# A change to a kernel

A Trainium2 kernel in raw Bass. Each change is traced through the code before it is run; then its result is given, and at the end why.

## The inputs

From the reference program:

~~~python
kernel_name = 'mk_vit_tower_cls_d1_tok_img768_r4_08d37b'
~~~

The reference program's inputs, by name, type and shape:

~~~text
x: float32 [16, 3, 96, 96]
cls_tok: float32 [1, 1, 192]
L0_tok_W: float32 [192, 768]
L0_tok_b: float32 [192]
L0_tok_ln_w: float32 [192]
L0_tok_ln_b: float32 [192]
L0_attn_down_W: float32 [192, 96]
L0_attn_down_b: float32 [96]
L0_attn_up_W: float32 [96, 192]
L0_attn_up_b: float32 [192]
L0_attn_f_in_W: float32 [96, 384]
L0_attn_f_conv_w: float32 [192, 4]
L0_attn_f_conv_b: float32 [192]
L0_attn_f_xproj_W: float32 [192, 56]
L0_attn_f_dt_W: float32 [24, 192]
L0_attn_f_dt_b: float32 [192]
L0_attn_f_A_log: float32 [192, 16]
L0_attn_f_D: float32 [192]
L0_attn_f_out_W: float32 [192, 96]
L0_attn_f_ln_g: float32 [96]
L0_attn_f_ln_b: float32 [96]
L0_attn_b_in_W: float32 [96, 384]
L0_attn_b_conv_w: float32 [192, 4]
L0_attn_b_conv_b: float32 [192]
L0_attn_b_xproj_W: float32 [192, 56]
L0_attn_b_dt_W: float32 [24, 192]
L0_attn_b_dt_b: float32 [192]
L0_attn_b_A_log: float32 [192, 16]
L0_attn_b_D: float32 [192]
L0_attn_b_out_W: float32 [192, 96]
L0_attn_b_ln_g: float32 [96]
L0_attn_b_ln_b: float32 [96]
L0_ffn_Wg: float32 [192, 8]
L0_ffn_W1: float32 [8, 192, 1024]
L0_ffn_W2: float32 [8, 512, 192]
~~~

## The kernel

This version passes the check below. Parts that the changes do not touch are left out, as marked.

~~~python
from contextlib import ExitStack
import numpy as np
import concourse.bass as bass
from concourse import mybir
ALU = mybir.AluOpType
ACT = mybir.ActivationFunctionType
AX = mybir.AxisListType
F32 = mybir.dt.float32
BF16 = mybir.dt.bfloat16
F16 = mybir.dt.float16
U32 = mybir.dt.uint32
P = 128
IMAGES, PATCH, SIDE = 16, 16, 6
SEQ = SIDE * SIDE + 1
N = IMAGES * SEQ
HALF = N // 2
TILES = -(-N // P)
NP_ = TILES * P
D = 192
DK = D // 2
PIX = 3 * PATCH * PATCH
PK = PIX // P
BN = 96
DI = 192
CH = 2 * DI
CC = CH // P
NS, TAPS, R = 16, 4, 24
E, TOP, H = 8, 2, 512
CAP = int(1.2 * N / E)
HC = H // P
KSLOTS = E * CAP
SLOTS = TOP * KSLOTS
EPS = 1e-5
SPLIT = 1024.0
QUADS = NS // 4
SEL = CC * NS
DT_BANK = (2, 0, 4)
DROP = 4096.0
C_W, C_B, C_DTB, C_D, C_A = 0, TAPS, TAPS + 1, TAPS + 2, TAPS + 3
CPAR = C_A + NS
R_TB, R_LW, R_UB, R_G = 0, D, 2 * D, 3 * D
RPAR = R_G + 2 * BN
W_DOWN, W_XS, W_Z, W_UP, W_G = 0, 2 * BN, 2 * BN + CH, 2 * BN + 2 * CH, 2 * BN + 2 * CH + D
W96 = W_G + 2 * E
K_PATCH, K_REV, K_CMP, K_BASE, K_TOK = np.cumsum([0, TILES, E, TILES * E, TILES]).tolist()
KCON = K_TOK + TILES
EXT = 3
XB, XC, XDT = 0, 2 * NS, 4 * NS
XROWS = XDT + 2 * R
def vit_mamba_moe(nc, a):
    with ExitStack() as ctx:
        def sb(name, shape, dt=F32):
            return ctx.enter_context(nc.sbuf_tensor(name, shape, dt))
        def sem(name):
            return ctx.enter_context(nc.semaphore(name))
# ... lines 56 to 58 left out
        rowp = sb("rowp", [P, RPAR])
# ... lines 60 to 65 left out
        outw = sb("outw", [P, CC, BN])
# ... lines 67 to 73 left out
        stats = sb("stats", [P, TILES, 2, 6])
        mv = sb("mv", [P, TILES, 2, 2])
        veps = sb("veps", [P, TILES, 2])
        halfpow = sb("halfpow", [P, TILES, 2])
        rst = sb("rst", [P, TILES, 2])
        h0 = sb("h0", [P, TILES, D])
# ... lines 80 to 106 left out
        yn = zn
# ... lines 108 to 140 left out
        ps = ctx.enter_context(nc.psum_tensor("ps", [P, 8, 512], F32))
        def halves(b):
            return ps[:, b:b + 2, 0:HALF]
        def split(ap):
            return ap.rearrange("p (s c) -> p s c", s=2)
        def img(ap, lo, hi):
            return ap.rearrange("p (i t) -> p i t", t=SEQ)[:, :, lo:hi]
# ... lines 148 to 158 left out
        s_v = sem("vector_chain")
        s_a = sem("scalar_chain")
        s_idle = sem("idle_operand_ready")
        s_var = sem("variance_ready")
# ... lines 163 to 188 left out
        s_lg = sem("log_done")
        s_relu = sem("relu_done")
        s_dt = sem("dt_ready")
        s_midc = sem("middle_part_of_C")
        s_loc = sem("low_part_of_C")
        s_du = sem("du_ready")
        s_aexp = sem("A_exponential")
        s_nA = sem("negA_ready")
        s_zero = sem("borders_zeroed")
        s_uD = sem("uD_ready")
        s_ysb = sem("y_copied")
        s_B = [sem(f"B_in_psum{i}") for i in range(2)]
        s_C = [sem(f"C_in_psum{i}") for i in range(2)]
        s_Bs = [sem(f"B_copied{i}") for i in range(2)]
        s_dA = [sem(f"dA_ready{i}") for i in range(2)]
        s_dbu = [sem(f"dBu_ready{i}") for i in range(4)]
        s_scan = [sem(f"scan_done{i}") for i in range(2)]
        s_hc = [sem(f"hC_ready{i}") for i in range(2)]
        s_acc = [sem(f"hC_summed{i}") for i in range(2)]
        s_gate = sem("y_gated")
        s_gr = sem("y_reversed")
        s_o = sem("mixer_out_in_psum")
        s_yc = sem("backward_centred")
        s_yb = sem("backward_scaled")
        s_yn = sem("mixer_normed")
        s_yt = sem("y_transposed")
        s_ytc = sem("yT_ready")
        s_up = sem("up_in_psum")
        s_x2 = sem("ffn_input_ready")
        s_xt = sem("ffn_input_transposed")
        s_xtc = sem("ffn_input_T_ready")
        s_lgp = sem("logits_in_psum")
        s_m = sem("score_gap_ready")
        s_em = sem("score_exp_ready")
        s_oh = sem("onehot_ready")
        s_pos = sem("positions_in_psum")
        s_disp = sem("dispatch_tiles")
        s_xh = sem("xhi_ready")
        s_xrr = sem("xrest_ready")
        s_xl = sem("xlo_ready")
        s_g = sem("gathered_in_psum")
        s_gc = [sem(f"gathered_copied{k}") for k in range(2)]
        s_w1 = [sem(f"up_weights{i}") for i in range(2)]
        s_w2 = [sem(f"down_weights{i}") for i in range(2)]
        s_hp = [sem(f"hidden_in_psum{i}") for i in range(2)]
# ... lines 234 to 249 left out
        def _(sp):
# ... lines 251 to 255 left out
            sp.dma_start(sel[:], a["sel"]).then_inc(s_sel, 16)
            sp.dma_start(outw[:], a["outw"]).then_inc(s_late, 16)
            sp.dma_start(tri[:], a["tri"]).then_inc(s_route, 16)
            sp.dma_start(ones[:], a["ones"]).then_inc(s_route, 16)
# ... lines 260 to 265 left out
            sp.dma_start(a["out"][N:, :].rearrange("(k c) d -> c k d", k=TOP), zrow[:].rearrange("c (k d) -> c k d", k=TOP)).then_inc(s_fill, 16)
            sp.wait_ge(s_var, 5)
            for t in range(TILES):
                rows = min(P, N - t * P)
                sp.dma_start(a["out"][t * P:t * P + rows, :], h0[0:rows, t, :]).then_inc(s_fill, 16)
            def load_up(e, slot, done):
                sp.wait_ge(s_hp[1], done)
                sp.dma_start(w1s[slot][:], a["W1"][bass.ds(e, 1)].rearrange("o p k h -> (o p) k h")).then_inc(s_w1[slot], 16)
            def load_down(e, slot, uses):
                sp.wait_ge(s_yec[slot], (uses + 1) * TOP)
                sp.dma_start(w2s[slot][:], a["W2"][bass.ds(e, 1)].rearrange("o p k h -> (o p) k h")).then_inc(s_w2[slot], 16)
# ... lines 277 to 285 left out
        def _(pool):
# ... lines 287 to 290 left out
            nc.gpsimd.memset(xlo[:, :, D:D + 1], 0.0).then_inc(s_ext, 1)
            def rstd(n, d=0):
                pool.wait_ge(s_var, n)
                nc.gpsimd.tensor_scalar(veps[:, :, d], mv[:, :, d, 1], EPS, None, ALU.add).then_inc(s_ve, 1)
                pool.wait_ge(s_ve, n)
                nc.gpsimd.tensor_tensor(rst[:, :, d], veps[:, :, d], halfpow[:, :, d], ALU.pow).then_inc(s_rs, 1)
            nc.gpsimd.memset(halfpow[:], -0.5).then_inc(s_hp5, 1)
            pool.wait_ge(s_hp5, 1)
            rstd(1)
            rstd(2)
            for c in range(CC):
                pool.wait_ge(s_u, c + 1)
                nc.gpsimd.tensor_scalar(uD[:, c, :], u[:, c, :], chanp[:, c, C_D:C_D + 1], None, ALU.mult).then_inc(s_uD, 1)
            pool.wait_ge(s_uD, CC)
            pool.wait_ge(s_midc, 1)
            nc.gpsimd.tensor_tensor(cparts[4 * NS:6 * NS, :], bcr[XC:XDT, :], cparts[2 * NS:4 * NS, :], ALU.subtract).then_inc(s_loc, 1)
            pool.wait_ge(s_loc, 1)
            def pool_quad(c, q):
                for i in range(4):
                    pool.wait_ge(s_Bs[i % 2], q * 2 + (c * 8 + i // 2 + 1))
                    nc.gpsimd.tensor_tensor(dBu[i], du[:, c, :], Bs[i % 2][:], ALU.mult).then_inc(s_dbu[i], 1)
            for i in range(4):
                pool.sem_inc(s_dbu[i], 1)
            for c in range(CC):
                pool.wait_ge(s_du, c + 1)
                if c == 0:
                    with pool.Fori(0, QUADS) as q:
                        pool_quad(c, q)
                    pool.wait_ge(s_lg, CC)
                    nc.gpsimd.memset(gR[:, :, N:], 0.0).then_inc(s_zero, 1)
                else:
                    with pool.Fori(0, QUADS - 1) as q:
                        pool_quad(c, q)
                    if c == 1:
                        pool.wait_ge(s_sz, CC)
                        pool.wait_ge(s_ysb, 1)
                        nc.gpsimd.tensor_tensor(g[:, 0, 0:N], ysb, sz[:, 0, :], ALU.mult).then_inc(s_gate, 1)
                    pool_quad(c, QUADS - 1)
            pool.wait_ge(s_ysb, 2)
            nc.gpsimd.tensor_tensor(g[:, 1, 0:N], ysb, sz[:, 1, :], ALU.mult).then_inc(s_gate, 1)
            nc.gpsimd.tensor_tensor(gR[:, 0, 0:N][:, ::-1], ysb, sz[:, 1, :], ALU.mult).then_inc(s_gate, 1)
            rstd(3, 1)
            rstd(4, 0)
            rstd(5)
            for i in range(2):
                pool.sem_inc(s_yfree[i], 1)
            pool.wait_ge(s_ic, 1)
            number = info[:].rearrange("c (b x) -> c b x", x=EXT)[:, :, 0]
            nc.gpsimd.tensor_scalar(empty[:], number, 0.0, None, ALU.is_equal).then_inc(s_dest, 1)
            nc.gpsimd.tensor_scalar(dest[:], number, SPLIT, -1.0, ALU.mult, ALU.add).then_inc(s_dest, 1)
            pool.wait_ge(s_dump, 16)
            pool.wait_ge(s_dest, 2)
            nc.gpsimd.tensor_tensor(empty[:], empty[:], dump[:], ALU.mult).then_inc(s_dest, 1)
            pool.wait_ge(s_dest, 3)
            nc.gpsimd.tensor_tensor(dest[:], dest[:], empty[:], ALU.add).then_inc(s_dest, 1)
            pool.wait_ge(s_dest, 4)
            nc.gpsimd.tensor_copy(destu[:], dest[:]).then_inc(s_dest, 1)
            pool.wait_ge(s_dest, 5)
            pool.wait_ge(s_fill, 16 * (TILES + 1))
            for e in range(E):
                if e > 0:
                    pool.wait_ge(s_yst[(e - 1) % 2], 16 * TOP * ((e - 1) // 2 + 1))
                    pool.sem_inc(s_yfree[(e - 1) % 2], 1)
                for k in range(TOP):
# ... lines 355 to 361 left out
        def _(act):
            chain = [0]
            def link(ins):
                chain[0] += 1
                ins.then_inc(s_a, 1)
                act.wait_ge(s_a, chain[0])
            for k in range(PK):
                act.dma_start(tokW[:, k, :], a["tokW"][:, k, :]).then_inc(s_px[k], 16)
            act.dma_start(rowp[:], a["rowp"].broadcast_to([P, RPAR])).then_inc(s_par, 16)
            act.dma_start(kcon[:], a["kcon"]).then_inc(s_par, 16)
            act.dma_start(w96[:], a["w96"]).then_inc(s_w96, 16)
# ... lines 373 to 376 left out
            act.wait_ge(s_zt, 3)
            nc.scalar.activation(znT[:, 512:1024], ps[0:DK, 6, :], ACT.Copy).then_inc(s_ztc, 1)
            nc.scalar.activation(znT[:, 1024:1280], ps[0:DK, 7, 0:256], ACT.Copy).then_inc(s_ztc, 1)
            act.wait_ge(s_hf, 1)
            nc.scalar.activation(hR[:], hF[:, ::-1], ACT.Copy).then_inc(s_hr, 1)
            act.wait_ge(s_hw, 1)
            for c in range(CC):
                act.wait_ge(s_xs, c + 1)
                link(nc.scalar.activation(split(xs[:, c, :]), halves(2 * c + 2), ACT.Copy))
                nc.scalar.activation(xc[:, c, :], xs[:, c, :], ACT.Identity, bias=halfw[:, c, TAPS:TAPS + 1],
                                     scale=halfw[:, c, TAPS - 1:TAPS]).then_inc(s_xc0, 1)
            for c in range(CC):
                act.wait_ge(s_xc, c + 1)
                nc.scalar.activation(th[:, c, :], xc[:, c, :], ACT.Tanh).then_inc(s_th, 1)
                act.wait_ge(s_zp, c + 1)
                nc.scalar.activation(split(sz[:, c, :]), halves(2 * c), ACT.Tanh, scale=0.5)
                nc.scalar.activation(split(zs[:, c, :]), halves(2 * c), ACT.Copy).then_inc(s_zth, 1)
            act.preload_act_table_set("natural_log_exp_and_others")
            nc.scalar.activation(negA[:].rearrange("p (c n) -> p c n", c=CC), chanp[:, :, C_A:C_A + NS], ACT.Exp).then_inc(s_aexp, 1)
            act.wait_ge(s_xp, 1)
            nc.scalar.activation(split(xdt[XDT:XROWS, :]), ps[XDT:XROWS, 6:8, 0:HALF], ACT.Copy).then_inc(s_xdt, 1)
            nc.scalar.activation(split(bparts[2 * NS:4 * NS, :]), ps[XB:XC, 6:8, 0:HALF], ACT.Copy).then_inc(s_hi, 1)
            nc.scalar.activation(split(cparts[0:2 * NS, :]), ps[XC:XDT, 6:8, 0:HALF], ACT.Copy).then_inc(s_hi, 1)
            def log1p_exp(c):
                act.wait_ge(s_ab, c + 1)
                link(nc.scalar.activation(ex[:, c, :], ab[:, c, :], ACT.Exp, scale=-1.0))
                nc.scalar.activation(lg[:, c, :], ex[:, c, :], ACT.Ln, bias=1.0).then_inc(s_lg, 1)
            for c in range(CC):
                act.wait_ge(s_dtp, c + 1)
                nc.scalar.activation(split(ab[:, c, :]), halves(DT_BANK[c]), ACT.Abs, bias=chanp[:, c, C_DTB:C_DTB + 1]).then_inc(s_ab, 1)
                if c == 0:
                    act.wait_ge(s_r1, 1)
                    nc.scalar.activation(bparts[0:2 * NS, :], bcr[XB:XC, :], ACT.Copy).then_inc(s_mid, 1)
                    log1p_exp(0)
            for c in range(1, CC):
# ... lines 412 to 414 left out
            def copy_b(slot, uses):
                act.wait_ge(s_B[slot], uses)
                nc.scalar.activation(split(Bs[slot][:]), halves(2), ACT.Copy).then_inc(s_Bs[slot], 1)
            def act_quad(c, q, copies, mid=None):
                for pair in range(2):
                    for i in range(2):
                        act.wait_ge(s_scan[i], q * 2 + (c * 8 + pair + 1))
                        nc.scalar.activation(img(dA[i][:], 1, SEQ), img(dt[:, c, :], 1, SEQ), ACT.Exp,
                                             scale=negA[:, bass.ds(q * 4 + (c * NS + 2 * pair + i), 1)]).then_inc(s_dA[i], 1)
                        if 2 * pair + i < copies:
                            act.wait_ge(s_dbu[2 * pair + i], q + (c * QUADS + 2))
                            copy_b(i, q * 2 + (c * 8 + pair + 2))
                    if pair == 0 and mid:
                        mid()
            def copy_y(c):
                for i in range(2):
                    act.wait_ge(s_acc[i], 8 * (c + 1) + 1)
                if c > 0:
                    act.wait_ge(s_gate, c)
                nc.scalar.activation(split(ysb), halves(0), ACT.Copy, scale=0.5).then_inc(s_ysb, 1)
            copy_b(0, 1)
            copy_b(1, 1)
            for c in range(CC):
                act.wait_ge(s_dt, c + 1)
                if c > 0:
                    act_quad(c, 0, 4, lambda: copy_y(c - 1))
                with act.Fori(min(c, 1), QUADS - (c == CC - 1)) as q:
                    act_quad(c, q, 4)
            act_quad(CC - 1, QUADS - 1, 2)
            act.preload_act_table_set("exp_and_others")
            act.wait_ge(s_rs, 3)
            act.wait_ge(s_yc, 1)
            for t in range(TILES):
                nc.scalar.activation(yn[:, t, BN:2 * BN], yn[:, t, BN:2 * BN], ACT.Copy, scale=rst[:, t, 1:2]).then_inc(s_yb, 1)
            act.wait_ge(s_yt, 4)
            nc.scalar.activation(yT[:, 0:512], ps[0:BN, 6, :], ACT.Identity, bias=bsum[:, 0:1]).then_inc(s_ytc, 1)
            act.wait_ge(s_yt, TILES)
            nc.scalar.activation(yT[:, 512:640], ps[0:BN, 7, 0:128], ACT.Identity, bias=bsum[:, 0:1]).then_inc(s_ytc, 1)
            act.wait_ge(s_xt, 3)
            nc.scalar.activation(xfT[:, 512:1024], ps[0:DK, 6, :], ACT.Copy).then_inc(s_xtc, 1)
            nc.scalar.activation(xfT[:, 1024:1280], ps[0:DK, 7, 0:256], ACT.Copy).then_inc(s_xtc, 1)
            nc.scalar.activation(xhi[:, :, 0:D], zn[:], ACT.Copy, scale=SPLIT).then_inc(s_xh, 1)
            act.wait_ge(s_m, 1)
            nc.scalar.activation(em[:], dm[:], ACT.Exp).then_inc(s_em, 1)
            act.wait_ge(s_xrr, 1)
            nc.scalar.activation(xlo[:, :, 0:D], xr[:], ACT.Copy).then_inc(s_xl, 1)
            for q in range(4):
                act.wait_ge(s_g, 2 * q + 1)
                cols = slice(q * SLOTS // 4, (q + 1) * SLOTS // 4)
                nc.scalar.activation(xgT[0:DK, 0, cols], ps[0:DK, 4 + 2 * (q % 2), 0:SLOTS // 4], ACT.Copy,
                                     scale=1.0 / SPLIT).then_inc(s_gc[0], 1)
            for i in range(2):
                act.sem_inc(s_yec[i], TOP)
            def gate_tanh(j, i):
                for s in range(2):
                    act.wait_ge(s_hp[s], j * 2 + (i + 1))
                    act.wait_ge(s_hg[s], j * 2 + (i + 1))
                    nc.scalar.activation(thg[s][:], ps[:, 2 * s:2 * s + 2, 2 * CAP:4 * CAP], ACT.Tanh,
                                         scale=0.5).then_inc(s_ht[s], 1)
            def copy_out(j, i):
                act.wait_ge(s_yfree[i], j + 1)
                for k in range(TOP):
                    act.wait_ge(s_ye[i], j * TOP + (TOP + k + 1))
                    nc.scalar.activation(ye[i][:, k, :], ps[0:CAP, 4 + 2 * k + i, 0:D], ACT.Copy,
                                         scale=info[:, bass.ds(j * (2 * EXT) + ((k * E + i) * EXT + 1 + k), 1)]).then_inc(s_yec[i], 1)
            gate_tanh(0, 0)
            act.wait_ge(s_info, 1)
            nc.scalar.activation(info[:], ps[0:CAP, 6, 0:TOP * E * EXT], ACT.Copy).then_inc(s_ic, 1)
            act.wait_ge(s_ic, 1)
            with act.Fori(0, E // 2 - 1) as j:
                gate_tanh(j, 1)
                copy_out(j, 0)
                gate_tanh(j + 1, 0)
                copy_out(j, 1)
            gate_tanh(E // 2 - 1, 1)
            copy_out(E // 2 - 1, 0)
            copy_out(E // 2 - 1, 1)
        @block.vector
        def _(dve):
            chain = [0]
            V = nc.vector
            V.memset(idle[:], 0.0).then_inc(s_idle, 1)
            def link(ins):
                chain[0] += 1
                ins.then_inc(s_v, 1)
                dve.wait_ge(s_v, chain[0])
            def step(ins):
                chain[0] += 1
                ins.then_inc(s_v, 1)
                return chain[0]
            def settle():
                dve.wait_ge(s_v, chain[0])
            def moments(cols, src, ready):
                for t in range(TILES):
                    ready(t)
                    for d in range(cols):
                        step(V.bn_stats(stats[:, t, d, :], src(t, d)))
                settle()
                for d in reversed(range(cols)):
                    for t in range(TILES):
                        last = V.bn_aggr(mv[:, t, d, :], stats[:, t, d, :])
                    last.then_inc(s_var, 1)
            dve.wait_ge(s_par, 48)
            done = []
            for t in range(TILES):
                dve.wait_ge(s_y, t + 1)
                done.append(step(V.scalar_tensor_tensor(h0[:, t, :], rowp[:, R_TB:R_TB + D], kcon[:, K_PATCH + t:K_PATCH + t + 1],
                                                        ps[:, t, 0:D], ALU.mult, ALU.add)))
            moments(1, lambda t, d: h0[:, t, :], lambda t: dve.wait_ge(s_v, done[t]))
            dve.wait_ge(s_var, 1)
            for t in range(TILES):
                step(V.scalar_tensor_tensor(h0[:, t, :], h0[:, t, :], mv[:, t, 0, 0:1], rowp[:, R_LW:R_LW + D], ALU.subtract, ALU.mult))
            settle()
            dve.wait_ge(s_rs, 1)
            done = [step(V.scalar_tensor_tensor(h0[:, t, :], h0[:, t, :], rst[:, t, 0:1], base[:, t, :], ALU.mult, ALU.add))
                    for t in range(TILES)]
            moments(1, lambda t, d: h0[:, t, :], lambda t: dve.wait_ge(s_v, done[t]))
            dve.wait_ge(s_var, 2)
            dve.wait_ge(s_rs, 2)
            for t in range(TILES):
                V.tensor_scalar(zn[:, t, :], h0[:, t, :], mv[:, t, 0, 0:1], rst[:, t, 0:1],
                                ALU.subtract, ALU.mult).then_inc(s_zn, 1)
            dve.wait_ge(s_zn, TILES)
            step(V.tensor_tensor(h0[:], h0[:], rowp[:, None, R_UB:R_UB + D].broadcast_to([P, TILES, D]), ALU.add))
            dve.wait_ge(s_zt, 1)
            V.tensor_copy(znT[:, 0:512], ps[0:DK, 5, :]).then_inc(s_ztc, 1)
            dve.wait_ge(s_chp, 16)
            V.tensor_scalar(halfw[:], chanp[:, :, 0:TAPS + 1], 0.5, None, ALU.mult).then_inc(s_hw, 1)
            dve.wait_ge(s_w96, 32)
            step(V.tensor_tensor(bsum[:], col96[:, 1:2], col96[:, 2:3], ALU.add))
            dve.wait_ge(s_h, 1)
            V.tensor_scalar(split(hF[:]), ps[0:BN, 0:2, 0:HALF], col96[:, 0:1], None, ALU.add).then_inc(s_hf, 1)
            dve.wait_ge(s_hw, 1)
            def silu_u(c):
                dve.wait_ge(s_th, c + 1)
                V.scalar_tensor_tensor(u[:, c, :], th[:, c, :], 1.0, xc[:, c, :], ALU.add, ALU.mult).then_inc(s_u, 1)
            done = [0] * CC
            for c, k in ((0, 1), (0, 2), (1, 1), (0, 3), (1, 2), (2, 1), (1, 3), (2, 2), (2, 3)):
                if k == 1:
                    dve.wait_ge(s_xc0, c + 1)
                else:
                    dve.wait_ge(s_v, done[c])
                o = img(xc[:, c, :], k, SEQ)
                ins = V.scalar_tensor_tensor(o, img(xs[:, c, :], 0, SEQ - k), halfw[:, c, TAPS - 1 - k:TAPS - k], o,
                                             ALU.mult, ALU.add)
                if k < TAPS - 1:
                    done[c] = step(ins)
                else:
                    ins.then_inc(s_xc, 1)
            for c in range(CC):
                silu_u(c)
# ... lines 566 to 568 left out
            dve.wait_ge(s_hi, 1)
            V.tensor_tensor(split(bcr[XB:XC, :]), ps[XB:XC, 6:8, 0:HALF], split(bparts[2 * NS:4 * NS, :]), ALU.subtract).then_inc(s_r1, 1)
            dve.wait_ge(s_hi, 2)
            V.tensor_tensor(split(bcr[XC:XDT, :]), ps[XC:XDT, 6:8, 0:HALF], split(cparts[0:2 * NS, :]), ALU.subtract).then_inc(s_r1, 1)
            dve.wait_ge(s_aexp, 1)
            V.tensor_scalar(negA[:], negA[:], -1.0, None, ALU.mult).then_inc(s_nA, 1)
            dve.wait_ge(s_r1, 2)
            V.tensor_copy(cparts[2 * NS:4 * NS, :], bcr[XC:XDT, :]).then_inc(s_midc, 1)
            def step_size(c):
                dve.wait_ge(s_relu, c + 1)
                dve.wait_ge(s_lg, c + 1)
                V.tensor_tensor(dt[:, c, :], dt[:, c, :], lg[:, c, :], ALU.add).then_inc(s_dt, 1)
                dve.wait_ge(s_dt, c + 1)
                V.tensor_tensor(du[:, c, :], dt[:, c, :], u[:, c, :], ALU.mult).then_inc(s_du, 1)
            for c in range(CC):
                dve.wait_ge(s_ab, c + 1)
                V.tensor_scalar(split(dt[:, c, :]), halves(DT_BANK[c]), chanp[:, c, C_DTB:C_DTB + 1], 0.0, ALU.add, ALU.max).then_inc(s_relu, 1)
                if c == 0:
                    dve.wait_ge(s_mid, 1)
                    V.tensor_tensor(bparts[4 * NS:6 * NS, :], bcr[XB:XC, :], bparts[0:2 * NS, :], ALU.subtract).then_inc(s_lo, 1)
                    step_size(0)
            for c in range(1, CC):
# ... lines 591 to 596 left out
                for pair in range(2):
                    uses = q * 2 + (c * 8 + pair)
                    for i in range(2):
                        dve.wait_ge(s_dA[i], uses + 1)
                        dve.wait_ge(s_dbu[2 * pair + i], q + (c * QUADS + 2))
                        dve.wait_ge(s_hc[i], uses + 1)
                        V.tensor_tensor_scan(hs[i][:], dA[i][:], dBu[2 * pair + i], 0.0, ALU.mult, ALU.add).then_inc(s_scan[i], 1)
                    for i in range(2):
                        dve.wait_ge(s_C[i], uses + 1)
                        dve.wait_ge(s_acc[i], uses + 1)
                        dve.wait_ge(s_scan[i], uses + 2)
                        V.tensor_tensor(split(hc[i][:]), split(hs[i][:]), halves(4 + 2 * i), ALU.mult).then_inc(s_hc[i], 1)
            for c in range(CC):
                with dve.Fori(0, QUADS) as q:
                    dve_quad(c, q)
            dve.wait_ge(s_sz, CC)
            dve.wait_ge(s_zero, 4)
            for i in range(2):
                dve.wait_ge(s_acc[i], 8 * CC + 1)
            V.scalar_tensor_tensor(split(gR[:, 1, 0:N][:, ::-1]), halves(0), 0.5, split(sz[:, 2, :]),
                                   ALU.mult, ALU.mult).then_inc(s_gr, 1)
            o_of = lambda t, d: ps[:, t // 2 * 2 + d, (t % 2) * BN:(t % 2 + 1) * BN]
            moments(2, o_of, lambda t: dve.wait_ge(s_o, min(t // 2 * 2 + 2, TILES)))
            dve.wait_ge(s_var, 4)
            for d in (1, 0):
                for t in range(TILES):
                    ins = V.scalar_tensor_tensor(yn[:, t, d * BN:(d + 1) * BN], o_of(t, d), mv[:, t, d, 0:1],
                                                 rowp[:, R_G + d * BN:R_G + (d + 1) * BN], ALU.subtract, ALU.mult)
                    if d == 0 or t < TILES - 1:
                        step(ins)
                    else:
                        ins.then_inc(s_yc, 1)
            settle()
            dve.wait_ge(s_rs, 4)
            for t in range(TILES):
                dve.wait_ge(s_yb, t + 1)
                V.scalar_tensor_tensor(yn[:, t, 0:BN], yn[:, t, 0:BN], rst[:, t, 0:1], yn[:, t, BN:2 * BN],
                                       ALU.mult, ALU.add).then_inc(s_yn, 1)
            done = []
            for t in range(TILES):
                dve.wait_ge(s_up, min(t // 2 * 2 + 2, TILES))
                done.append(step(V.tensor_tensor(h0[:, t, :], h0[:, t, :], ps[:, t // 2, (t % 2) * D:(t % 2 + 1) * D], ALU.add)))
            moments(1, lambda t, d: h0[:, t, :], lambda t: dve.wait_ge(s_v, done[t]))
            dve.wait_ge(s_var, 5)
            dve.wait_ge(s_rs, 5)
            for t in range(TILES):
                V.tensor_scalar(zn[:, t, :], h0[:, t, :], mv[:, t, 0, 0:1], rst[:, t, 0:1],
                                ALU.subtract, ALU.mult).then_inc(s_x2, 1)
            dve.wait_ge(s_xt, 1)
            V.tensor_copy(xfT[:, 0:512], ps[0:DK, 5, :]).then_inc(s_xtc, 1)
            dve.wait_ge(s_xh, 1)
            V.scalar_tensor_tensor(xr[:], zn[:], SPLIT, xhi[:, :, 0:D], ALU.mult, ALU.subtract).then_inc(s_xrr, 1)
            rev = kcon[:, None, K_REV:K_REV + E].broadcast_to([P, TILES, E])
            cmp = kcon[:, K_CMP:K_CMP + TILES * E].rearrange("p (t e) -> p t e", e=E)
            lgt = ps[:, 4, 0:TILES * E].rearrange("p (t e) -> p t e", e=E)
            dve.wait_ge(s_lgp, 1)
            for k in range(TOP):
                src = (lgt, lg2[:])[k]
                link(V.tensor_reduce(mx[:, k, :], src, AX.X, ALU.max))
                link(V.tensor_tensor(key[:], src, mx[:, k, :].rearrange("p (t o) -> p t o", o=1).broadcast_to([P, TILES, E]), ALU.is_equal))
                link(V.tensor_tensor(key[:], key[:], rev, ALU.mult))
                link(V.tensor_reduce(km[:, :, k], key[:], AX.X, ALU.max))
                ins = V.tensor_tensor(ohb[:, :, k, :], cmp, km[:, :, k:k + 1].broadcast_to([P, TILES, E]), ALU.is_equal)
                if k == 0:
                    link(ins)
                    link(V.scalar_tensor_tensor(lg2[:], ohb[:, :, 0, :], -3.0e38, lgt, ALU.mult, ALU.add))
                else:
                    ins.then_inc(s_oh, 1)
            V.tensor_tensor(dm[:], mx[:, 1, :], mx[:, 0, :], ALU.subtract).then_inc(s_m, 1)
            step(V.scalar_tensor_tensor(eb[:], km[:], -float(CAP),
                                        kcon[:, K_BASE:K_BASE + TILES].rearrange("p (t o) -> p t o", o=1).broadcast_to([P, TILES, TOP]),
                                        ALU.mult, ALU.add))
# ... lines 669 to 676 left out
            def dispatch(k):
                for t in range(TILES):
                    V.tensor_scalar(disp[:, t, k * KSLOTS:(k + 1) * KSLOTS], iota[:], slot[:, t, k:k + 1], None,
                                    ALU.is_equal).then_inc(s_disp, 1)
# ... lines 681 to 688 left out
            dve.wait_ge(s_ext, 3)
            V.scalar_tensor_tensor(xlo[:, :, D + 1:D + EXT], wtk, SPLIT, xhi[:, :, D + 1:D + EXT], ALU.mult, ALU.subtract).then_inc(s_ext, 1)
            dispatch(1)
            for q in range(4):
# ... lines 693 to 710 left out
        def _(pe):
            mm = nc.tensor.matmul
            def keep_warm(count, bank):
                with pe.Fori(0, max(count // 4, 1)):
                    for _ in range(min(count, 4)):
                        mm(ps[:, bank, :], idle[:, 0:P], idle[:], start=True, stop=True)
            pe.wait_ge(s_idle, 1)
            keep_warm(8, 7)
            for k in range(PK):
                pe.wait_ge(s_px[k], 32)
                for t in range(TILES):
                    last = mm(ps[:, t, 0:D], xT[:, k, t * P:(t + 1) * P], tokW[:, k, :], start=k == 0, stop=k == PK - 1)
                    if k == PK - 1:
                        last.then_inc(s_y, 1)
            def transpose_rows(ready, done):
                for q in range(2 * TILES):
                    k, t = divmod(q, TILES)
                    pe.wait_ge(ready, t + 1 if k == 0 else TILES)
                    last = nc.tensor.transpose(ps[0:DK, 5 + q // 4, (q % 4) * P:(q % 4 + 1) * P],
                                               zn[:, t, k * DK:(k + 1) * DK], ident[:])
                    if q % 4 == 3 or q == 2 * TILES - 1:
                        last.then_inc(done, 1)
            pe.wait_ge(s_id, 16)
            keep_warm(44, 7)
# ... lines 735 to 738 left out
            for h in range(2):
                for k in range(2):
                    last = mm(ps[0:BN, h, 0:HALF], w96[:, W_DOWN + k * BN:W_DOWN + (k + 1) * BN],
                              znT[:, k * NP_ + h * HALF:k * NP_ + (h + 1) * HALF], start=k == 0, stop=k == 1)
            last.then_inc(s_h, 1)
            parts = [[(0, P, hF)], [(0, 64, hF), (64, P, hR)], [(0, P, hR)]]
            def in_proj(col, bank, c, done):
                for lo, hi, src in parts[c]:
                    for h in range(2):
                        last = mm(ps[lo:hi, bank + h, 0:HALF], w96[:, col + c * P + lo:col + c * P + hi],
                                  src[:, h * HALF:(h + 1) * HALF], start=True, stop=True)
                last.then_inc(done, 1)
            keep_warm(2, 4)
            pe.wait_ge(s_hf, 1)
# ... lines 753 to 763 left out
            for c in range(CC):
                pe.wait_ge(s_u, c + 1)
                for h in range(2):
                    last = mm(ps[0:XROWS, 6 + h, 0:HALF], xpw[:, c, :], u[:, c, h * HALF:(h + 1) * HALF],
                              start=c == 0, stop=c == CC - 1)
            last.then_inc(s_xp, 1)
            pe.wait_ge(s_zth, 2)
            keep_warm(4, 2)
            pe.wait_ge(s_dtw, 16)
            pe.wait_ge(s_xdt, 1)
            for c in range(CC):
                pe.wait_ge(s_zth, max(DT_BANK[c] // 2, c - 1) + 1)
                for h in range(2):
                    last = mm(ps[:, DT_BANK[c] + h, 0:HALF], dtw[XDT:XROWS, c * P:(c + 1) * P],
                              xdt[XDT:XROWS, h * HALF:(h + 1) * HALF], start=True, stop=True)
                last.then_inc(s_dtp, 1)
            def bcast(bank, parts, idx, done):
                for h in range(2):
                    last = mm(ps[:, bank + h, 0:HALF], sel[:, idx, :].rearrange("p o m -> p (o m)"),
                              parts[:, h * HALF:(h + 1) * HALF], start=True, stop=True)
                last.then_inc(done, 1)
            pe.wait_ge(s_sel, 16)
            pe.wait_ge(s_lo, 1)
# ... lines 787 to 793 left out
            for k in range(1, 5):
                if k == 3:
                    keep_warm(4, 0)
                pe.wait_ge(s_Bs[(k - 1) % 2], (k - 1) // 2 + 1)
                bcast(2, bparts, slice(k, k + 1), s_B[k % 2])
                if k < 3:
                    bcast(2 + 2 * k, cparts, slice(k - 1, k), s_C[k - 1])
            pe.wait_ge(s_uD, CC)
            for i in range(2):
                pe.sem_inc(s_acc[i], 1)
            def pe_quad(c, q, more_b=4, more_c=4):
                for i in range(4):
                    pe.wait_ge(s_hc[i % 2], q * 2 + (c * 8 + i // 2 + 2))
                    for h in range(2):
                        last = mm(ps[:, h, 0:HALF], ident[:], hc[i % 2][:, h * HALF:(h + 1) * HALF],
                                  start=False, stop=False, skip_group_check=True)
                    last.then_inc(s_acc[i % 2], 1)
                    if i < more_c:
                        bcast(4 + 2 * (i % 2), cparts, bass.ds(q * 4 + (c * NS + i + 2), 1), s_C[i % 2])
                    if i < more_b:
                        pe.wait_ge(s_Bs[i % 2], q * 2 + (c * 8 + i // 2 + 3))
                        bcast(2, bparts, bass.ds(q * 4 + (c * NS + i + 5), 1), s_B[(i + 1) % 2])
            for c in range(CC):
                if c > 0:
                    pe.wait_ge(s_ysb, c)
                for h in range(2):
                    mm(ps[:, h, 0:HALF], ident[:], uD[:, c, h * HALF:(h + 1) * HALF],
                       start=True, stop=False, skip_group_check=True)
                with pe.Fori(0, QUADS - 2 * (c == CC - 1)) as q:
                    pe_quad(c, q)
            pe_quad(CC - 1, QUADS - 2, more_b=3)
            pe_quad(CC - 1, QUADS - 1, more_b=0, more_c=2)
            keep_warm(4, 2)
            pe.wait_ge(s_late, 16)
            pe.wait_ge(s_gate, 3)
            pe.wait_ge(s_zero, 4)
            pe.wait_ge(s_gr, 1)
            for t in range(TILES):
                rows = slice(t * P, (t + 1) * P)
                of, ob = (ps[:, t // 2 * 2 + d, (t % 2) * BN:(t % 2 + 1) * BN] for d in range(2))
                mm(of, g[:, 0, rows], outw[:, 0, :], start=True, stop=False)
                mm(of, g[0:64, 1, rows], outw[0:64, 1, :], start=False, stop=True)
                mm(ob, gR[:, 1, rows], outw[:, 2, :], start=True, stop=False)
                mm(ob, gR[64:P, 0, rows], outw[64:P, 1, :], start=False, stop=True).then_inc(s_o, 1)
            keep_warm(16, 6)
            for t in range(TILES):
                pe.wait_ge(s_yn, t + 1)
                nc.tensor.transpose(ps[0:BN, 6 + t // 4, (t % 4) * P:(t % 4 + 1) * P], yn[:, t, 0:BN],
                                    ident[:]).then_inc(s_yt, 1)
            keep_warm(4, 5)
            pe.wait_ge(s_ytc, 2)
            for t in range(TILES):
                mm(ps[:, t // 2, (t % 2) * D:(t % 2 + 1) * D], yT[:, t * P:(t + 1) * P], w96[:, W_UP:W_UP + D],
                   start=True, stop=True).then_inc(s_up, 1)
            keep_warm(24, 5)
            transpose_rows(s_x2, s_xt)
            keep_warm(4, 3)
            pe.wait_ge(s_xtc, 3)
            for t in range(TILES):
                for k in range(2):
                    last = mm(ps[:, 4, t * E:(t + 1) * E], xfT[:, k * NP_ + t * P:k * NP_ + (t + 1) * P],
                              w96[:, W_G + k * E:W_G + (k + 1) * E], start=k == 0, stop=k == 1)
            last.then_inc(s_lgp, 1)
            keep_warm(8, 3)
            pe.wait_ge(s_route, 48)
            pe.wait_ge(s_oh, 1)
            for t in range(TILES):
                for b in range(t + 1):
                    last = mm(ps[:, 5, t * TOP * E:(t + 1) * TOP * E], tri[:] if b == t else ones[:],
                              ohb[:, b].rearrange("p k e -> p (k e)"), start=b == 0, stop=b == t)
            last.then_inc(s_pos, 1)
            keep_warm(8, 3)
            pe.wait_ge(s_xl, 1)
            for q in range(4):
                for k in range(2):
# ... lines 869 to 874 left out
                    for t in range(TILES):
                        pe.wait_ge(s_disp, t + 1 if q < 2 else TILES + t + 1)
                        for part in (xhi, xlo):
                            last = mm(ps[0:width, 4 + 2 * (q % 2) + k, 0:SLOTS // 4], part[:, t, k * DK:k * DK + width],
                                      disp[:, t, q * SLOTS // 4:(q + 1) * SLOTS // 4], start=n == 0, stop=n == 2 * TILES - 1)
                            n += 1
                    last.then_inc(s_g, 1)
            for k in range(2):
                pe.wait_ge(s_gc[k], 3)
            for i in range(2):
                pe.sem_inc(s_ye[i], TOP)
            def up(j, i):
                pe.wait_ge(s_w1[i], j * 16 + 16)
                for s in range(2):
                    pe.wait_ge(s_act[s], j * 2 + (i + 1))
                    for q in range(2 * s, 2 * s + 2):
                        for half in range(2):
                            for k in range(2):
                                src = xgT[0:DK, k, :].rearrange("p (k e c) -> p e k c", k=TOP, e=E)[:, bass.ds(j * 2 + i, 1)]
                                col = half * H + q * P
                                last = mm(ps[:, q, half * 2 * CAP:(half + 1) * 2 * CAP].rearrange("p (k c) -> p k c", k=TOP),
                                          w1s[i][:, k, col:col + P], src.rearrange("p o k c -> p (o k) c"),
                                          start=k == 0, stop=k == 1)
                    last.then_inc(s_hp[s], 1)
            def down(j, i):
                pe.wait_ge(s_w2[i], j * 16 + 16)
                pe.wait_ge(s_yec[i], (j + 1) * TOP)
                if i == 0:
                    pe.wait_ge(s_ic, 1)
                for s in range(2):
                    pe.wait_ge(s_act[s], j * 2 + (i + 2))
                for k in range(TOP):
                    for q in range(HC):
                        last = mm(ps[0:CAP, 4 + 2 * k + i, 0:D], act_t[i][:, q, k * CAP:(k + 1) * CAP],
                                  w2s[i][:, q, :], start=q == 0, stop=q == HC - 1)
                    last.then_inc(s_ye[i], 1)
            up(0, 0)
            for k in range(2):
                pe.wait_ge(s_gc[k], 4)
            for b in range(TOP * E):
                last = nc.tensor.transpose(ps[0:CAP, 6, b * EXT:(b + 1) * EXT], xgT[DK:DK + EXT, 1, b * CAP:(b + 1) * CAP],
                                           ident[DK:DK + EXT, DK:DK + EXT])
            last.then_inc(s_info, 1)
            with pe.Fori(0, E // 2 - 1) as j:
                up(j, 1)
# ... lines 920 to 925 left out
def kernel(**inputs):
# ... lines 927 to 929 left out
    I = {k: np.asarray(v) for k, v in inputs.items()}
    f32 = np.float32
    def both(name):
        v = np.concatenate([I["L0_attn_f_" + name], I["L0_attn_b_" + name]], axis=0)
        return v.reshape((CC, P) + v.shape[1:]).swapaxes(0, 1)
# ... lines 935 to 942 left out
    rowp = np.concatenate([I["L0_tok_b"], I["L0_tok_ln_w"], I["L0_attn_up_b"], I["L0_attn_f_ln_g"],
                           I["L0_attn_b_ln_g"]])[None]
    col96 = np.stack([I["L0_attn_down_b"], I["L0_attn_f_ln_b"], I["L0_attn_b_ln_b"]], axis=1)
    def rows96(w):
        return w.reshape(2, DK, -1).transpose(1, 0, 2).reshape(DK, -1)
# ... lines 948 to 965 left out
    rev = np.tile(E - np.arange(E), (P, 1))
# ... lines 967 to 969 left out
    arrays = {
# ... lines 971 to 980 left out
        "iota": np.tile(np.arange(KSLOTS), (P, 1)).astype(np.float16),
# ... lines 982 to 987 left out
    aps = {k: nc.dram_tensor(k + "_dram", v.shape, mybir.dt.from_np(v.dtype), kind="ExternalInput").ap()
           for k, v in arrays.items()}
    aps["out"] = nc.dram_tensor("out_dram", (N + TOP * CAP, D), F32, kind="ExternalOutput").ap()
# ... lines 991 to 994 left out
~~~

## The check

Each version is built for the chip and then run in the instruction-level simulator with its race detector on. The run must end, and the outputs must be finite and agree with the reference within bounds. A version can fail by a data race, a semaphore race, a deadlock, NaN or inf, wrong values, a read of memory that it has not written, or a refusal by the build. The simulator fills memory that was never written with NaN and refuses most reads of bytes that still belong to an earlier tile.

## Change 1, to the kernel above

~~~diff
--- before.py
+++ after.py
@@ -207,9 +207,10 @@
         s_acc = [sem(f"hC_summed{i}") for i in range(2)]
         s_gate = sem("y_gated")
         s_gr = sem("y_reversed")
-        s_o = sem("mixer_out_in_psum")
-        s_yc = sem("backward_centred")
-        s_yb = sem("backward_scaled")
+        s_o = sem("backward_out_in_psum")
+        s_of = sem("forward_out_in_psum")
+        s_yc = sem("directions_centred")
+        s_yf = sem("forward_scaled")
         s_yn = sem("mixer_normed")
         s_yt = sem("y_transposed")
         s_ytc = sem("yT_ready")
@@ -329,8 +330,8 @@
             pool.wait_ge(s_ysb, 2)
             nc.gpsimd.tensor_tensor(g[:, 1, 0:N], ysb, sz[:, 1, :], ALU.mult).then_inc(s_gate, 1)
             nc.gpsimd.tensor_tensor(gR[:, 0, 0:N][:, ::-1], ysb, sz[:, 1, :], ALU.mult).then_inc(s_gate, 1)
-            rstd(3, 1)
-            rstd(4, 0)
+            rstd(3, 0)
+            rstd(4, 1)
             rstd(5)
             for i in range(2):
                 pool.sem_inc(s_yfree[i], 1)
@@ -445,7 +446,7 @@
             act.wait_ge(s_rs, 3)
             act.wait_ge(s_yc, 1)
             for t in range(TILES):
-                nc.scalar.activation(yn[:, t, BN:2 * BN], yn[:, t, BN:2 * BN], ACT.Copy, scale=rst[:, t, 1:2]).then_inc(s_yb, 1)
+                nc.scalar.activation(yn[:, t, 0:BN], yn[:, t, 0:BN], ACT.Copy, scale=rst[:, t, 0:1]).then_inc(s_yf, 1)
             act.wait_ge(s_yt, 4)
             nc.scalar.activation(yT[:, 0:512], ps[0:BN, 6, :], ACT.Identity, bias=bsum[:, 0:1]).then_inc(s_ytc, 1)
             act.wait_ge(s_yt, TILES)
@@ -504,23 +505,21 @@
                 return chain[0]
             def settle():
                 dve.wait_ge(s_v, chain[0])
-            def moments(cols, src, ready):
+            def moments(src, ready, d=0):
                 for t in range(TILES):
                     ready(t)
-                    for d in range(cols):
-                        step(V.bn_stats(stats[:, t, d, :], src(t, d)))
+                    step(V.bn_stats(stats[:, t, d, :], src(t)))
                 settle()
-                for d in reversed(range(cols)):
-                    for t in range(TILES):
-                        last = V.bn_aggr(mv[:, t, d, :], stats[:, t, d, :])
-                    last.then_inc(s_var, 1)
+                for t in range(TILES):
+                    last = V.bn_aggr(mv[:, t, d, :], stats[:, t, d, :])
+                last.then_inc(s_var, 1)
             dve.wait_ge(s_par, 48)
             done = []
             for t in range(TILES):
                 dve.wait_ge(s_y, t + 1)
                 done.append(step(V.scalar_tensor_tensor(h0[:, t, :], rowp[:, R_TB:R_TB + D], kcon[:, K_PATCH + t:K_PATCH + t + 1],
                                                         ps[:, t, 0:D], ALU.mult, ALU.add)))
-            moments(1, lambda t, d: h0[:, t, :], lambda t: dve.wait_ge(s_v, done[t]))
+            moments(lambda t: h0[:, t, :], lambda t: dve.wait_ge(s_v, done[t]))
             dve.wait_ge(s_var, 1)
             for t in range(TILES):
                 step(V.scalar_tensor_tensor(h0[:, t, :], h0[:, t, :], mv[:, t, 0, 0:1], rowp[:, R_LW:R_LW + D], ALU.subtract, ALU.mult))
@@ -528,7 +527,7 @@
             dve.wait_ge(s_rs, 1)
             done = [step(V.scalar_tensor_tensor(h0[:, t, :], h0[:, t, :], rst[:, t, 0:1], base[:, t, :], ALU.mult, ALU.add))
                     for t in range(TILES)]
-            moments(1, lambda t, d: h0[:, t, :], lambda t: dve.wait_ge(s_v, done[t]))
+            moments(lambda t: h0[:, t, :], lambda t: dve.wait_ge(s_v, done[t]))
             dve.wait_ge(s_var, 2)
             dve.wait_ge(s_rs, 2)
             for t in range(TILES):
@@ -615,28 +614,30 @@
                 dve.wait_ge(s_acc[i], 8 * CC + 1)
             V.scalar_tensor_tensor(split(gR[:, 1, 0:N][:, ::-1]), halves(0), 0.5, split(sz[:, 2, :]),
                                    ALU.mult, ALU.mult).then_inc(s_gr, 1)
-            o_of = lambda t, d: ps[:, t // 2 * 2 + d, (t % 2) * BN:(t % 2 + 1) * BN]
-            moments(2, o_of, lambda t: dve.wait_ge(s_o, min(t // 2 * 2 + 2, TILES)))
+            def centre(d, src):
+                for t in range(TILES):
+                    last = V.scalar_tensor_tensor(yn[:, t, d * BN:(d + 1) * BN], src(t), mv[:, t, d, 0:1],
+                                                  rowp[:, R_G + d * BN:R_G + (d + 1) * BN], ALU.subtract, ALU.mult)
+                last.then_inc(s_yc, 1)
+            of = lambda t: ps[:, 2, t * BN:(t + 1) * BN]
+            moments(of, lambda t: dve.wait_ge(s_of, 1), 0)
+            dve.wait_ge(s_var, 3)
+            centre(0, of)
+            ob = lambda t: ps[:, 3 + t // 2, (t % 2) * BN:(t % 2 + 1) * BN]
+            moments(ob, lambda t: dve.wait_ge(s_o, min(t // 2 * 2 + 2, TILES)), 1)
             dve.wait_ge(s_var, 4)
-            for d in (1, 0):
-                for t in range(TILES):
-                    ins = V.scalar_tensor_tensor(yn[:, t, d * BN:(d + 1) * BN], o_of(t, d), mv[:, t, d, 0:1],
-                                                 rowp[:, R_G + d * BN:R_G + (d + 1) * BN], ALU.subtract, ALU.mult)
-                    if d == 0 or t < TILES - 1:
-                        step(ins)
-                    else:
-                        ins.then_inc(s_yc, 1)
-            settle()
+            centre(1, ob)
+            dve.wait_ge(s_yc, 2)
             dve.wait_ge(s_rs, 4)
             for t in range(TILES):
-                dve.wait_ge(s_yb, t + 1)
-                V.scalar_tensor_tensor(yn[:, t, 0:BN], yn[:, t, 0:BN], rst[:, t, 0:1], yn[:, t, BN:2 * BN],
+                dve.wait_ge(s_yf, t + 1)
+                V.scalar_tensor_tensor(yn[:, t, 0:BN], yn[:, t, BN:2 * BN], rst[:, t, 1:2], yn[:, t, 0:BN],
                                        ALU.mult, ALU.add).then_inc(s_yn, 1)
             done = []
             for t in range(TILES):
                 dve.wait_ge(s_up, min(t // 2 * 2 + 2, TILES))
                 done.append(step(V.tensor_tensor(h0[:, t, :], h0[:, t, :], ps[:, t // 2, (t % 2) * D:(t % 2 + 1) * D], ALU.add)))
-            moments(1, lambda t, d: h0[:, t, :], lambda t: dve.wait_ge(s_v, done[t]))
+            moments(lambda t: h0[:, t, :], lambda t: dve.wait_ge(s_v, done[t]))
             dve.wait_ge(s_var, 5)
             dve.wait_ge(s_rs, 5)
             for t in range(TILES):
@@ -823,16 +824,19 @@
                     pe_quad(c, q)
             pe_quad(CC - 1, QUADS - 2, more_b=3)
             pe_quad(CC - 1, QUADS - 1, more_b=0, more_c=2)
-            keep_warm(4, 2)
             pe.wait_ge(s_late, 16)
             pe.wait_ge(s_gate, 3)
             pe.wait_ge(s_zero, 4)
+            for t in range(TILES):
+                rows = slice(t * P, (t + 1) * P)
+                of = ps[:, 2, t * BN:(t + 1) * BN]
+                mm(of, g[:, 0, rows], outw[:, 0, :], start=True, stop=False)
+                last = mm(of, g[0:64, 1, rows], outw[0:64, 1, :], start=False, stop=True)
+            last.then_inc(s_of, 1)
             pe.wait_ge(s_gr, 1)
             for t in range(TILES):
                 rows = slice(t * P, (t + 1) * P)
-                of, ob = (ps[:, t // 2 * 2 + d, (t % 2) * BN:(t % 2 + 1) * BN] for d in range(2))
-                mm(of, g[:, 0, rows], outw[:, 0, :], start=True, stop=False)
-                mm(of, g[0:64, 1, rows], outw[0:64, 1, :], start=False, stop=True)
+                ob = ps[:, 3 + t // 2, (t % 2) * BN:(t % 2 + 1) * BN]
                 mm(ob, gR[:, 1, rows], outw[:, 2, :], start=True, stop=False)
                 mm(ob, gR[64:P, 0, rows], outw[64:P, 1, :], start=False, stop=True).then_inc(s_o, 1)
             keep_warm(16, 6)
~~~

### Trace

1. Hunks in order.
   - Semaphores: `s_yb` goes; `s_of` and `s_yf` are added; `s_o` and `s_yc` are renamed strings.
   - Pool: `rstd(3, 1)`/`rstd(4, 0)` become `rstd(3, 0)`/`rstd(4, 1)`.
   - ACT: scales `yn[:, t, 0:BN]` by `rst[:, t, 0:1]` and increments `s_yf`.
   - DVE `moments`: one direction per call, signature `(src, ready, d=0)`; three callers are adapted.
   - DVE mixer: forward moments and `centre(0, of)` on bank 2, then backward moments and `centre(1, ob)` on banks 3 to 5; the combination uses `rst[:, t, 1:2]`.
   - PE: `keep_warm(4, 2)` goes; forward matmuls go into bank 2 before `wait_ge(s_gr, 1)`, backward ones into banks 3 + t//2 after it.

2. Shapes. N = 16·37 = 592, HALF = 296, TILES = 5, BN = 96. `of` at t = 4 is columns 384:480 of bank 2, 1920 of 2048 bytes. `ob`: t = 0,1 in bank 3, t = 2,3 in bank 4, t = 4 in bank 5; columns end at 192. Each matmul stays inside one bank.

3. Is bank 2 still being read when PE starts `of`? Banks 2 and 3 hold the B broadcast, read by ACT in `copy_b` through `halves(2)`. The new waits `s_gate` 3 and `s_zero` 4 stand in front of `of`; `s_ysb` 2 alone does not cover the last copy: it is produced inside `act_quad(2, 0, ...)`, well before that copy. Another chain covers the last copy. The last `pe_quad(2, 3, more_b=0, more_c=2)` waits at i = 3 for `s_hc[1]` ≥ 3·2 + 16 + 1 + 2 = 25. That count comes from DVE's last `hc[1]` product, which follows its wait on `s_scan[1]`; that scan waited on `s_dbu[3]`, and Pool's product waited on `s_Bs[1]` for the copy of index 47. So the last ACT read of banks 2 and 3 is complete before PE passes the `s_hc` wait.

4. Banks 4 and 5 for `ob`: they hold C for slot 0, read by DVE in `halves(4 + 2 * i)`. PE's i = 2 wait on `s_hc[0]` ≥ 25 follows the last slot-0 product. With `more_c=2` the last quad broadcasts C only at i = 0,1, which are consumed by the products waited on at i = 2,3. Banks 3, 4 and 5 are free.

5. Does the early forward pass collide with DVE's read of y? DVE reads `halves(0)`, banks 0 and 1, to make `gR[:, 1]`. PE now writes bank 2 in that window; the PSUM page forbids two engines in one bank and quadrant, and these are different banks. The backward matmuls wait for `s_gr`.

6. Forward inputs. `g[:, 0]` is written at Pool's first gate and `g[0:64, 1]` at its second; `pe.wait_ge(s_gate, 3)` covers both. The columns 592:640 depend on the `s_zero` memsets, with the wait of 4 still in front. One of those memsets, `gR[:, :, N:]`, is printed; the others are in left-out lines, but the count is the same as before. `outw` is under `s_late` 16. The backward part needs `gR[:, 0]` (third gate) and `gR[:, 1]` (`s_gr`); both are waited for.

7. Accumulation flags. In bank 2 tile t+1's `start=True` clears written bits over the whole bank. Does it break tile t? Tile t's two matmuls are adjacent and end with `stop=True` before tile t+1 starts; nothing later accumulates into tile t. Data bytes are kept, as the Trainium skill's PSUM page states that only bits are cleared. The same holds in banks 3 to 5. The y group in banks 0 and 1 is left with `stop=False`, and the next writers there are the `up` matmuls with `start=True`.

8. DVE reads against PE writes. All forward `bn_stats` wait for `s_of` 1, on the last forward matmul; matmuls complete in program order. PE then writes banks 3 to 5 while DVE reads bank 2. For `ob`, t = 0,1 wait for `s_o` ≥ 2 (bank 3 finished), t = 2,3 for 4 (bank 4 finished), t = 4 for 5. No bank is read while being filled. `centre(1, ob)` comes after all five.

9. Later reuse. `keep_warm(16, 6)` writes bank 6, whose C readers ended at step 4. `keep_warm(4, 5)` overwrites bank 5, and `up` overwrites bank 2: both follow PE's `s_yn` waits up to 5, and `s_yn` follows `dve.wait_ge(s_yc, 2)`, after both `centre` passes. Closed.

10. Variance counts. Norm one gives `s_var` 1, norm two 2, forward 3, backward 4, FFN 5. Pool's `rstd(3, 0)` waits for 3 and reads `mv[:, :, 0, 1]`, just written by the forward `bn_aggr`; `rstd(4, 1)` waits for 4 and reads `mv[:, :, 1, 1]`. `rstd(5)` reads d = 0 again. Each `s_var` increment sits on the last of five aggregates on a strict FIFO queue. During `rstd(3, 0)` DVE may write `mv[:, t, 1, :]`, a disjoint slice. `halfpow` is set for both d.

11. ACT: `wait_ge(s_rs, 3)` is now forward rstd, `wait_ge(s_yc, 1)` forward centring. It scales columns 0:96 while DVE may write columns 96:192 in `centre(1)`: disjoint. Can a different increment meet `s_yc` ≥ 1? The second comes from the same DVE queue after `settle()` and the `s_var` 4 wait, so the first is always first.

12. Combination: `yn[:, t, BN:2 * BN] * rst[:, t, 1:2] + yn[:, t, 0:BN]`. Backward columns are ordered by `s_yc` 2, `rst` d = 1 by `s_rs` 4, the scaled forward columns by `s_yf` t+1; `s_yf` has five increments, the last wait is 5. Output equals in1 exactly, so the in-place write is elementwise. The sum equals the old one with the roles swapped; gains `R_G + d * BN` keep d = 0 forward, matching `L0_attn_f_ln_g` first in the host's `rowp`.

13. Same-engine hazards on DVE. `centre(0)` reads `mv` after `s_var` 3; backward `bn_stats` write `stats[:, t, 1, :]`, which forward aggregates do not read. `stats` d = 0 is rewritten only in the FFN norm. The missing `step` calls in `centre` are replaced by `s_yc` 2, after which all ten centring results are done.

14. New overlap: `centre(0)` now writes `yn`, which is `zn`, while PE may still read `gR` and `outw`. Does `zn` share bytes with them? `outw` is its own `sb`; the definitions of `zn` and `gR` are left out. `yn = zn` is the one printed alias, and no printed line places `gR` there. `zn`'s last printed read before this is the first `transpose_rows`, long finished.

15. Deadlock? PE forward needs `s_gate` 3 and `s_zero`, neither of which depends on DVE's mixer moments. DVE issues `gR[:, 1]` before waiting for `s_of`; PE issues `s_of` before waiting for `s_gr`. Pool finishes its gates before `rstd(3, 0)`. ACT finishes its scan work before `s_rs` 3. No cycle. The removed `keep_warm` carried no semaphore, and no printed line still names `s_yb`.

16. The riskiest new access is the forward write of bank 2 against ACT's last `copy_b`; PE's `pe.wait_ge(s_hc[i % 2], ...)` in the last quad closes it through scan, product and copy. What remains is the unseen placement of `zn` and `gR`. A pass is forecast.

Verdict before the run: it passes the check (chance of passing: 88 in 100).

### Result

The version passed the check.

## Why change 1 passed

A near version failed with a data race:

~~~text
PsumBankConflict: PSUM bank conflict (core 0): DVE READ(ps) and the earlier PE WRITE(ps) both use PSUM bank 6, partitions 0-31, and nothing orders them: the earlier instruction is PE instruction #490 and engine DVE is only synchronized with PE instructions through #474.
Prior Instruction I-1928 :  PE Matmult out=[dt.float32@ps_set+3072:[[4096, 128], [1, 512]]] in=[dt.bfloat16@idle_set:[[512, 128], [1, 512]], dt.bfloat16@idle_set:[[512, 128], [1, 128]]] start_tensor_calc=True stop_tensor_calc=True tile_size=(128, 128) tile_position=(0, 0) 
[cut]
~~~

From that version to this one:

~~~diff
--- before.py
+++ after.py
@@ -624,5 +624,5 @@
             dve.wait_ge(s_var, 3)
             centre(0, of)
-            ob = lambda t: ps[:, 4 + t // 2, (t % 2) * BN:(t % 2 + 1) * BN]
+            ob = lambda t: ps[:, 3 + t // 2, (t % 2) * BN:(t % 2 + 1) * BN]
             moments(ob, lambda t: dve.wait_ge(s_o, min(t // 2 * 2 + 2, TILES)), 1)
             dve.wait_ge(s_var, 4)
@@ -837,5 +837,5 @@
             for t in range(TILES):
                 rows = slice(t * P, (t + 1) * P)
-                ob = ps[:, 4 + t // 2, (t % 2) * BN:(t % 2 + 1) * BN]
+                ob = ps[:, 3 + t // 2, (t % 2) * BN:(t % 2 + 1) * BN]
                 mm(ob, gR[:, 1, rows], outw[:, 2, :], start=True, stop=False)
                 mm(ob, gR[64:P, 0, rows], outw[64:P, 1, :], start=False, stop=True).then_inc(s_o, 1)
~~~

The place most easily broken is the bank of the last backward tile. Directly after the backward matmuls PE issues `keep_warm(16, 6)`, which writes bank 6 and waits for no DVE read. DVE reads the tile after `s_o` ≥ 5 in `bn_stats`, then again in `centre(1, ob)`.

With `ob = ps[:, 3 + t // 2, ...]` the five tiles take banks 3, 3, 4, 4, 5, so bank 6 holds no mixer output. The next PE writes into bank 5, `keep_warm(4, 5)`, come after `pe.wait_ge(s_yn, t + 1)` up to 5, and `s_yn` follows both centring passes.

The near version used `4 + t // 2`, putting t = 4 in bank 6. Its message names a DVE read and PE's idle matmul #490 there, with DVE synchronized only through #474. The gap of 16 equals the sixteen matmuls of `keep_warm(16, 6)`, so #474 is likely the last `s_o` matmul. The cut message does not say which DVE read; a t = 4 read is likely.

Rule (PSUM page, and the message): two engines may not access one bank and quadrant unordered. Before the change, `t // 2 * 2 + d` put the last backward tile in bank 5 too.

The trace in hindsight. The forecast was right. Step 3 calls the waits `s_gate` 3 and `s_zero` 4 new, but the diff prints both as unchanged lines; the chain it then follows through `s_hc` holds. Steps 2 and 9 decide it: step 2 puts `ob` in banks 3 to 5, step 9 finds only ended C readers in bank 6 and places `keep_warm(4, 5)` behind `s_yn`. Step 9 did not spell out that one bank higher would collide.

Recounted: step 3's `s_hc` value is 6 + 16 + 1 + 2 = 25, and step 2's last column group is 384:480, 1920 bytes. Steps 6 and 14 rested on left-out lines (the other `s_zero` memsets, the definitions of `zn` and `gR`); the pass settles these doubts for the simulator. A chip run is not run.

To carry over. When matmul outputs move to other PSUM banks, check each new bank against later warm-up matmuls on PE that wait for no reader, not only against the bank's earlier users.
